# Repacking SBUF for the conditional ternary FFN: one more large slot, a shared half-size pool, borrowed scratch space, and the last result block kept in PSUM

A Trainium2 kernel in Tile, reviewed for correctness before it was run.

## The reference

~~~python
import numpy as np
import jax
import jax.numpy as jnp
def _softmax(x, axis=-1):
    return jax.nn.softmax(x, axis=axis)
def _gelu(x):
    return jax.nn.gelu(x, approximate=True)
def _silu(x):
    return jax.nn.silu(x)
def _sigmoid(x):
    return jax.nn.sigmoid(x)
def _layernorm(x, axis=-1, eps=1e-05):
    m = jnp.mean(x, axis=axis, keepdims=True)
    v = jnp.var(x, axis=axis, keepdims=True)
    return (x - m) / jnp.sqrt(v + eps)
def _scatter_add(tgt, idx, src, axis=0):
    return tgt.at[idx].add(src)
def _segment_sum(src, seg, n):
    return jax.ops.segment_sum(src, seg, n)
kernel_name = 'mk_adaln_ffn_d1_seqx_r4_644fcb'
def setup_inputs(seed: int=0):
    np.random.seed(seed)
    _w = jnp.asarray
    def _rec_inputs():
        import jax
        import jax.numpy as jnp
        _rk = jax.random.key(seed)
        x = -7.109e-05 + 0.9999 * jax.random.normal(jax.random.fold_in(_rk, 1), (128, 64, 512), jnp.float32)
        _lenS = 64 - jax.random.randint(jax.random.fold_in(_rk, 7), (128,), 0, max(1, 64 // 4) + 1, jnp.int32)
        _lenS2 = 64 - jax.random.randint(jax.random.fold_in(_rk, 8), (128,), 0, max(1, 64 // 4) + 1, jnp.int32)
        itok_B_1_198 = jax.random.randint(jax.random.fold_in(_rk, 11), (128,), 1, 199, jnp.int32)
        return (x, itok_B_1_198)
    x, itok_B_1_198 = _rec_inputs()
    def _L0_cond_setup():
        import jax, jax.numpy as jnp
        import numpy as np
        B, C, T = (128, 64, 512)
        S, D = (200, 64)
        key = jax.random.key(seed)
        k1, k2, k3 = jax.random.split(key, 3)
        x = jax.random.normal(k1, (B, C, T), dtype=jnp.float32)
        conditions = jax.random.randint(k2, (B,), 0, S, dtype=jnp.int64)
        weights = jax.random.normal(k3, (S, C, D), dtype=jnp.float32) / jnp.sqrt(jnp.float32(C))
        return {'x': x, 'conditions': conditions, 'weights': weights}
    _L0_cond_all = _L0_cond_setup()
    _L0_cond_in = {k: v for k, v in _L0_cond_all.items() if k in ('weights',)}
    del _L0_cond_all
    def _L0_ffn_setup():
        import jax, jax.numpy as jnp
        import numpy as np
        THRESHOLD = 0.05
        ACT_BITS = 4
        QMAX = 2 ** (ACT_BITS - 1) - 1
        EPS = 1e-08
        def ternarize(W, threshold):
            absW = jnp.abs(W)
            delta = threshold * jnp.max(absW)
            mask = absW > delta
            n = jnp.maximum(jnp.sum(mask), 1)
            alpha = jnp.sum(jnp.where(mask, absW, 0.0)) / n
            Wt = alpha * jnp.sign(W) * mask
            return W + jax.lax.stop_gradient(Wt - W)
        def ternary_linear(x, W, b, threshold=THRESHOLD):
            Wq = ternarize(W, threshold)
            return jnp.einsum('bsd,hd->bsh', x, Wq) + b
        def fp4_activation(x):
            scale = jnp.max(jnp.abs(x)) / QMAX + EPS
            q = jnp.clip(jnp.round(x / scale), -QMAX, QMAX) * scale
            return x + jax.lax.stop_gradient(q - x)
        key = jax.random.key(seed)
        k1, k2, k3, k4, k5 = jax.random.split(key, 5)
        B, S, D, H = (2, 1024, 512, 2048)
        x = jax.random.normal(k1, (B, S, D), dtype=jnp.float32)
        W1 = jax.random.normal(k2, (H, D), dtype=jnp.float32) * (1.0 / np.sqrt(D))
        b1 = jax.random.normal(k3, (H,), dtype=jnp.float32) * 0.02
        W2 = jax.random.normal(k4, (D, H), dtype=jnp.float32) * (1.0 / np.sqrt(H))
        b2 = jax.random.normal(k5, (D,), dtype=jnp.float32) * 0.02
        return {'x': x, 'W1': W1, 'b1': b1, 'W2': W2, 'b2': b2}
    _L0_ffn_all = _L0_ffn_setup()
    _L0_ffn_in = {k: v for k, v in _L0_ffn_all.items() if k in ('W1', 'b1', 'W2', 'b2')}
    del _L0_ffn_all
    return {'x': x, 'itok_B_1_198': itok_B_1_198, 'L0_cond_weights': _L0_cond_in['weights'], 'L0_ffn_W1': _L0_ffn_in['W1'], 'L0_ffn_b1': _L0_ffn_in['b1'], 'L0_ffn_W2': _L0_ffn_in['W2'], 'L0_ffn_b2': _L0_ffn_in['b2']}
def reference(x, itok_B_1_198, L0_cond_weights, L0_ffn_W1, L0_ffn_b1, L0_ffn_W2, L0_ffn_b2):
    import jax
    import jax.numpy as jnp
    def _L0_cond_ref(x, conditions, weights):
        import jax, jax.numpy as jnp
        import numpy as np
        B, C, T = (128, 64, 512)
        S, D = (200, 64)
        w = weights[conditions]
        return jnp.einsum('bct,bcd->bdt', x, w)
    def _L0_ffn_ref(x, W1, b1, W2, b2):
        import jax, jax.numpy as jnp
        import numpy as np
        THRESHOLD = 0.05
        ACT_BITS = 4
        QMAX = 2 ** (ACT_BITS - 1) - 1
        EPS = 1e-08
        def ternarize(W, threshold):
            absW = jnp.abs(W)
            delta = threshold * jnp.max(absW)
            mask = absW > delta
            n = jnp.maximum(jnp.sum(mask), 1)
            alpha = jnp.sum(jnp.where(mask, absW, 0.0)) / n
            Wt = alpha * jnp.sign(W) * mask
            return W + jax.lax.stop_gradient(Wt - W)
        def ternary_linear(x, W, b, threshold=THRESHOLD):
            Wq = ternarize(W, threshold)
            return jnp.einsum('bsd,hd->bsh', x, Wq) + b
        def fp4_activation(x):
            scale = jnp.max(jnp.abs(x)) / QMAX + EPS
            q = jnp.clip(jnp.round(x / scale), -QMAX, QMAX) * scale
            return x + jax.lax.stop_gradient(q - x)
        h = ternary_linear(x, W1, b1)
        h = jax.nn.gelu(h, approximate=False)
        y = ternary_linear(h, W2, b2)
        return fp4_activation(y)
    x = x + _L0_ffn_ref(_L0_cond_ref(x, itok_B_1_198, L0_cond_weights), L0_ffn_W1, L0_ffn_b1, L0_ffn_W2, L0_ffn_b2)
    return x
_drawn_inputs = setup_inputs
def setup_inputs(seed=0):
    import zlib
    import numpy as np
    out = dict(_drawn_inputs(seed))
    spreads = {}
    factors = {}
    for name, (base, spread) in spreads.items():
        noise = np.random.default_rng([zlib.crc32(name.encode()), seed]).standard_normal(out[name].shape)
        drawn = base * np.exp(spread * noise) if base else spread * noise
        out[name] = jnp.asarray(drawn.astype(out[name].dtype))
    for name, factor in factors.items():
        out[name] = (out[name] * factor).astype(out[name].dtype)
    return out
~~~

## The kernel before

This version passed the check below.

~~~python
from contextlib import ExitStack
import concourse.bass as bass
import concourse.tile as tile
from concourse import bass_isa, mybir
from concourse._compat import with_exitstack
from concourse.masks import make_identity
F32 = mybir.dt.float32
BF16 = mybir.dt.bfloat16
F32R = mybir.dt.float32r
F8 = mybir.dt.float8e4
I8 = mybir.dt.int8
I32 = mybir.dt.int32
AF = mybir.ActivationFunctionType
ALU = mybir.AluOpType
AX = mybir.AxisListType
PSUM = bass.MemoryType.PSUM
P = 128
THRESHOLD = 0.05
QMAX = 7.0
EPS = 1e-8
class InOrder:
    def __init__(self, tc, engine):
        self._tc, self._engine = tc, engine
    def __getattr__(self, name):
        make = getattr(self._engine, name)
        return lambda *args, **kw: self._tc.keep_in_program_order(make(*args, **kw))
@with_exitstack
def tile_cond_ternary_ffn(
    ctx: ExitStack,
    tc: tile.TileContext,
    x: bass.AP,
    conditions: bass.AP,
    weights: bass.AP,
    W1: bass.AP,
    b1: bass.AP,
    W2: bass.AP,
    b2: bass.AP,
    out: bass.AP,
):
    nc = tc.nc
    pe, act, dve, pool, sp = (
        InOrder(tc, e) for e in (nc.tensor, nc.scalar, nc.vector, nc.gpsimd, nc.sync)
    )
    B, C, T = x.shape
    S, _, D = weights.shape
    H = W1.shape[0]
    assert 2 * C == P and 2 * D == P and W1.shape[1] == T and C == D
    NT = T // P
    NH = H // P
    PAIRS = 4
    BLK = PAIRS * P
    NB = B // (2 * PAIRS)
    NG = 4
    GH = NH // NG
    WCH = GH * T
    LAG = 2
    const = ctx.enter_context(tc.tile_pool(name="const", bufs=1))
    big = ctx.enter_context(tc.tile_pool(name="big", bufs=21))
    gather = ctx.enter_context(tc.tile_pool(name="gather", bufs=2 * PAIRS))
    main = ctx.enter_context(ExitStack())
    hid = main.enter_context(tc.tile_pool(name="hid", bufs=3))
    wide = main.enter_context(tc.tile_pool(name="wide", bufs=3))
    ps_c = ctx.enter_context(tc.tile_pool(name="ps_c", bufs=2, space=PSUM))
    ps_h = ctx.enter_context(tc.tile_pool(name="ps_h", bufs=2, space=PSUM))
    ps_y = ctx.enter_context(tc.tile_pool(name="ps_y", bufs=1, space=PSUM))
    x_blk = x.rearrange("(n j p) c t -> n (p c) j t", j=PAIRS, p=2)
    out_blk = out.rearrange("(n j p) c t -> n (p c) j t", j=PAIRS, p=2)
    def load_x(n, pool=big, tag="big"):
        xt = pool.tile([P, PAIRS, T], F32, tag=tag, name=f"xt_{n}")
        for h in range(2):
            js = slice(h * PAIRS // 2, (h + 1) * PAIRS // 2)
            sp.dma_start(out=xt[:, js, :], in_=x_blk[n][:, js, :])
        return xt
    first = big.tile([P, 3, B], F32, tag="big", name="first")
    cond_i = first[:, 0, :].bitcast(I32)
    sp.dma_start(out=cond_i, in_=conditions.partition_broadcast(P))
    nat1, nat2 = [], []
    for g in range(NG):
        w = big.tile([P, GH, T], F32, tag="big", name=f"nat1_{g}")
        sp.dma_start(
            out=w, in_=W1[g * GH * P : (g + 1) * GH * P, :].rearrange("(k p) t -> p k t", p=P)
        )
        nat1.append(w)
    x_next = load_x(0)
    b1n = const.tile([NH, P], F32)
    sp.dma_start(out=b1n, in_=b1.rearrange("(k p) -> k p", p=P))
    for g in range(NG):
        w = big.tile([P, NT, GH * P], F32, tag="big", name=f"nat2_{g}")
        sp.dma_start(
            out=w,
            in_=W2[:, g * GH * P : (g + 1) * GH * P].rearrange("(i p) h -> p i h", p=P),
        )
        nat2.append(w)
    b2b = const.tile([P, T], F32)
    sp.dma_start(out=b2b, in_=b2.partition_broadcast(P))
    ident_b = const.tile([P, P], BF16)
    make_identity(nc, ident_b)
    ident_f = const.tile([P, P], F32)
    make_identity(nc, ident_f)
    ones_b = const.tile([P, T], BF16)
    pool.memset(ones_b, 1.0)
    ones_f = const.tile([P, P], F32)
    pool.memset(ones_f, 1.0)
    chan = const.tile([P, 1], I32)
    for h in range(2):
        pool.iota(chan[h * C : (h + 1) * C, :], pattern=[[0, 1]], base=0, channel_multiplier=1)
    chan_f = const.tile([P, 1], F32)
    dve.tensor_copy(chan_f, chan)
    rows = const.tile([P, B // 2], I32)
    cond_f = first[:, 1, :]
    dve.tensor_copy(cond_f, cond_i)
    wrap = first[:, 2, :]
    dve.tensor_scalar(wrap, cond_f, 0.0, float(S), ALU.is_lt, ALU.mult)
    dve.tensor_tensor(cond_f, cond_f, wrap, ALU.add)
    dve.tensor_scalar(cond_f, cond_f, 0.0, float(S - 1), ALU.max, ALU.min)
    cond_2 = cond_f.rearrange("p (j two) -> p j two", two=2)
    for h in range(2):
        half = slice(h * C, (h + 1) * C)
        dve.tensor_scalar(
            rows[half, :], cond_2[half, :, h], float(C), chan_f[half, :], ALU.mult, ALU.add
        )
    table = weights.rearrange("s c d -> (s c) d")
    diag = []
    for j in range(PAIRS):
        wd = const.tile([P, P], F32, tag=f"diag{j}", name=f"diag{j}")
        pool.memset(wd, 0.0)
        diag.append(wd)
    def fetch(n, j):
        pair = n * PAIRS + j
        wg = gather.tile([P, D], F32, tag="wg", name=f"wg_{pair}")
        pool.indirect_dma_start(
            out=wg[:, :],
            out_offset=None,
            in_=table,
            in_offset=bass.IndirectOffsetOnAxis(ap=rows[:, pair : pair + 1], axis=0),
        )
        return wg
    def place(j, wg):
        for h in range(2):
            half = slice(h * C, (h + 1) * C)
            pool.tensor_copy(diag[j][half, h * D : (h + 1) * D], wg[half, :])
    def parts(n):
        return [big.tile([P, NT, BLK], F32R, tag="big", name=f"x{k}_{n}") for k in range(2)]
    def split(src, hi, lo, engine=dve):
        act.copy(hi, src)
        engine.tensor_tensor(lo, src, hi, ALU.subtract)
    def mix(xt, j, pc):
        for c in range(NT):
            pe.matmul(
                out=pc[:, c, :],
                lhsT=xt[:, j, c * P : (c + 1) * P],
                rhs=diag[j],
                start=True,
                stop=True,
            )
    def condition(n, j, xt, two):
        pc = ps_c.tile([P, NT, P], F32, tag="pc", name=f"pc_{n}_{j}")
        mix(xt, j, pc)
        split(pc, *(t[:, :, j * P : (j + 1) * P] for t in two))
    w1t = big.tile([P, NH, NT, P], F8, tag="big", name="w1t")
    w2t = big.tile([P, NH, T], F8, tag="big", name="w2t")
    def spread(top1, out):
        wide_top = const.tile([P, P], F32, tag="wide_top", name=f"wide_{out.name}")
        dve.tensor_copy(wide_top, top1.to_broadcast([P, P]))
        tops = ps_c.tile([P, P], F32, tag="pc", name=f"tops_{out.name}")
        pe.transpose(tops, wide_top, ident_f)
        return tops
    def thresholds(w, top):
        top1 = const.tile([P, 1], F32, name=f"top1_{w}")
        dve.tensor_reduce(top1, top, AX.X, ALU.max)
        delta = const.tile([P, 1], F32, name=f"delta_{w}")
        tops = spread(top1, delta)
        yield
        dve.tensor_reduce(delta, tops, AX.X, ALU.max)
        dve.tensor_scalar(delta, delta, THRESHOLD, None, ALU.mult)
        minus = const.tile([P, 1], F32, name=f"minus_{w}")
        dve.tensor_scalar(minus, delta, -1.0, None, ALU.mult)
        yield delta, minus
    def alpha_of(w, sums, count):
        dve.tensor_scalar(count, count, 1.0, None, ALU.max)
        dve.reciprocal(count, count)
        alpha = const.tile([P, 1], F32, name=f"alpha_{w}")
        dve.tensor_tensor(alpha, sums, count, ALU.mult)
        return alpha
    def turn(dst, src, name):
        pt = ps_c.tile([P, len(src), NT, P], BF16, tag="pc", name=f"pt_{name}")
        for i, tiles in enumerate(src):
            for c, t in enumerate(tiles):
                pe.transpose(pt[:, i, c, :], t, ident_b)
        return lambda engine: (
            engine.copy(dst, pt, saturate=False)
            if engine is act
            else engine.tensor_copy(dst, pt, saturate=False)
        )
    def turn1(g, i, sign):
        hc = g * GH + 2 * i
        return turn(
            w1t[:, hc : hc + 2],
            [
                [sign[:, (2 * i + k) * T + c * P :][:, :P] for c in range(NT)]
                for k in range(2)
            ],
            f"1_{g}_{i}",
        )
    def turn2(g, i, sign):
        hc = g * GH + 2 * i
        return turn(
            w2t[:, hc : hc + 2].rearrange("p k (c d) -> p k c d", c=NT),
            [
                [sign[:, c * GH * P + (2 * i + k) * P :][:, :P] for c in range(NT)]
                for k in range(2)
            ],
            f"2_{g}_{i}",
        )
    def flat(w):
        return w.rearrange("p a b -> p (a b)")
    signs = [big.tile([P, 2, WCH], BF16, tag="big", name=f"signs_{i}") for i in range(2)]
    junk = big.tile([P, 2, WCH], BF16, tag="big", name="junk")
    above, above_last = junk[:, 0, :], junk[:, 1, :]
    top_1 = const.tile([P, NG], F32)
    sums1 = const.tile([P, NG], F32)
    def sign1(g):
        act.activation(signs[g // 2][:, g % 2, :], flat(nat1[g]), AF.Sign)
    def abs1(g):
        act.activation(flat(nat1[g]), flat(nat1[g]), AF.Abs)
    idle = ps_h.tile([P, T], F32, tag="ph", name="idle")
    for _ in range(64):
        pe.matmul(out=idle, lhsT=ones_b[:, :P], rhs=ones_b, start=True, stop=True)
    for g in range(NG):
        dve.tensor_reduce(
            top_1[:, g : g + 1], flat(nat1[g]), AX.X, ALU.max, apply_absolute_value=True
        )
    for g in range(NG):
        sign1(g)
        if g + 1 < NG:
            abs1(g)
    fetched = [fetch(0, j) for j in range(PAIRS)]
    for j in range(PAIRS):
        place(j, fetched[j])
    two_next = parts(0)
    pcs = []
    def mix0(j):
        pc = ps_y.tile([P, NT, P], F32, tag=f"py{j}", name=f"pc_0_{j}")
        mix(x_next, j, pc)
        act.copy(two_next[0][:, :, j * P : (j + 1) * P], pc)
        pcs.append(pc)
    find = thresholds("w1", top_1)
    next(find)
    mix0(0)
    delta1, minus1 = next(find)
    for j in range(1, PAIRS):
        mix0(j)
    tern1 = {}
    def mask1(g):
        both = big.tile([P, 2, WCH], BF16, tag="big", name=f"tern1_{g}")
        dve.tensor_scalar(both[:, 0, :], flat(nat1[g]), delta1, None, ALU.is_gt)
        tern1[g] = both
    def signed1(g):
        both = tern1[g]
        dve.tensor_tensor(
            both[:, 1, :], both[:, 0, :], signs[g // 2][:, g % 2, :], ALU.mult
        )
        return both[:, 1, :]
    def count1(g, number, first, final):
        for i in range(WCH // T):
            pe.matmul(
                out=number,
                lhsT=ones_b[:, :P],
                rhs=tern1[g][:, 0, i * T : (i + 1) * T],
                start=(first and i == 0),
                stop=(final and i == WCH // T - 1),
            )
    def above1(g):
        act.activation(
            above, flat(nat1[g]), AF.Relu, bias=minus1, accum_out=sums1[:, g : g + 1]
        )
    mask1(0)
    signed1(0)
    for j in range(PAIRS):
        part = slice(j * P, (j + 1) * P)
        dve.tensor_tensor(
            two_next[1][:, :, part], pcs[j], two_next[0][:, :, part], ALU.subtract
        )
    pb = ps_c.tile([P, NH], F32, tag="pc", name="pb")
    pe.transpose(pb, b1n, ident_f[:NH, :NH])
    b1t = const.tile([P, NH], F32)
    for i in range(2):
        turn1(0, i, tern1[0][:, 1, :])(act)
    dve.tensor_copy(b1t, pb)
    number = ps_y.tile([P, T], F32, tag="py3", name="number")
    count1(0, number, True, False)
    cond = {0: two_next}
    hidden = {}
    wide1 = {}
    wide2 = {}
    ypsum = {}
    ys = []
    ymax = const.tile([P, NB + 1, PAIRS], F32)
    alpha = {}
    def widen1(n, hc):
        w = wide.tile([P, NT, P], F32R, tag="w1f", name=f"w1f_{n}_{hc}")
        pool.tensor_copy(w, w1t[:, hc])
        wide1[n, hc] = w
    def widen2(n, hc):
        w = wide.tile([P, T], F32R, tag="w2f", name=f"w2f_{n}_{hc}")
        pool.tensor_copy(w, w2t[:, hc])
        wide2[n, hc] = w
    def layer1(n, hc, ph, pieces=1):
        w = wide1.pop((n, hc))
        for i in range(pieces):
            part = slice(i * BLK // pieces, (i + 1) * BLK // pieces)
            for c in range(NT):
                for k in range(2):
                    pe.matmul(
                        out=ph[:, part],
                        lhsT=w[:, c, :],
                        rhs=cond[n][k][:, c, part],
                        start=(c == 0 and k == 0),
                        stop=(c == NT - 1 and k == 1),
                    )
    def bend(n, hc, ph, two, hf, engine=dve):
        act.activation(hf, ph, AF.Gelu, bias=b1t[:, hc : hc + 1], scale=alpha[1])
        split(hf, *two, engine)
        hidden[n, hc] = two
    def layer2(n, hc, js=range(PAIRS)):
        two = hidden[n, hc]
        w = wide2[n, hc]
        if hc == 0:
            ypsum[n] = [
                ps_y.tile([P, T], F32, tag=f"py{j}", name=f"py{j}_{n}") for j in range(PAIRS)
            ]
        for j in js:
            for k in range(2):
                pe.matmul(
                    out=ypsum[n][j],
                    lhsT=two[k][:, j * P : (j + 1) * P],
                    rhs=w,
                    start=(hc == 0 and k == 0),
                    stop=(hc == NH - 1 and k == 1),
                )
    def result(n, j):
        if j == 0:
            ys.append(big.tile([P, PAIRS, T], F32, tag="big", name=f"y{n}"))
        dve.scalar_tensor_tensor(
            ys[n][:, j, :], ypsum[n][j], alpha[2], b2b, ALU.mult, ALU.add
        )
    def largest(n, j):
        dve.tensor_reduce(
            ymax[:, n, j : j + 1], ys[n][:, j, :], AX.X, ALU.max, apply_absolute_value=True
        )
    waiting = {}
    pairs0 = {}
    ring = big.tile([P, 4, BLK], F32, tag="big", name="ring")
    def early(hc):
        slot = hc % 5
        if slot < 2:
            ph = ps_h.tile([P, BLK], F32, tag="ph", name=f"ph_0_{hc}")
        else:
            ph = ps_y.tile([P, BLK], F32, tag=f"py{slot - 2}", name=f"ph_0_{hc}")
        layer1(0, hc, ph, 2 if hc == 0 else 1)
        waiting[hc] = ph
    def early_bend(hc):
        if hc % 2 == 0:
            pairs0[hc // 2] = big.tile([P, 2, 2, BLK], F32R, tag="big", name=f"h_{hc}")
        h = pairs0[hc // 2]
        bend(
            0,
            hc,
            waiting.pop(hc),
            [h[:, hc % 2, k, :] for k in range(2)],
            ring[:, hc % 4, :],
            pool if hc % 2 == 0 and hc < 10 else dve,
        )
    def alpha_1():
        total = ps_c.tile([P, NG], F32, tag="pc", name="total1")
        pe.matmul(out=total, lhsT=ones_f, rhs=sums1, start=True, stop=True)
        count = const.tile([P, 1], F32, name="count1")
        dve.tensor_reduce(count, number, AX.X, ALU.add)
        count_last = const.tile([P, 1], F32, name="count1_last")
        dve.tensor_reduce(count_last, number_last, AX.X, ALU.add)
        kept = const.tile([P, 1], F32, name="kept1")
        dve.tensor_reduce(kept, total, AX.X, ALU.add)
        dve.scalar_tensor_tensor(kept, count, delta1, kept, ALU.mult, ALU.add)
        dve.tensor_tensor(count, count, count_last, ALU.add)
        alpha[1] = alpha_of("w1", kept, count)
    top_2 = const.tile([P, NG], F32)
    delta = []
    signs2 = {}
    sums2 = const.tile([P, 2, NG], F32)
    def largest2(g):
        dve.tensor_reduce(
            top_2[:, g : g + 1], flat(nat2[g]), AX.X, ALU.max, apply_absolute_value=True
        )
    def signed2(g):
        delta2, minus2 = delta
        both = big.tile([P, 2, WCH], BF16, tag="big", name=f"tern2_{g}")
        signs2[g] = both
        dve.tensor_scalar(both[:, 0, :], flat(nat2[g]), minus2, None, ALU.is_lt)
        yield
        dve.scalar_tensor_tensor(
            both[:, 1, :], flat(nat2[g]), delta2, both[:, 0, :], ALU.is_gt, ALU.subtract
        )
        yield
    def sum2(g):
        both = signs2[g]
        act.activation(
            both[:, 0, :], both[:, 1, :], AF.Square, accum_out=sums2[:, 1, g : g + 1]
        )
        dve.tensor_tensor_reduce(
            out=flat(nat2[g]),
            in0=flat(nat2[g]),
            in1=both[:, 1, :],
            scale=1.0,
            scalar=0.0,
            op0=ALU.mult,
            op1=ALU.add,
            accum_out=sums2[:, 0, g : g + 1],
        )
    def alpha_2():
        total = ps_c.tile([P, 2, NG], F32, tag="pc", name="total2")
        pe.matmul(
            out=total.rearrange("p a g -> p (a g)"),
            lhsT=ones_f,
            rhs=sums2.rearrange("p a g -> p (a g)"),
            start=True,
            stop=True,
        )
        both = const.tile([P, 2], F32, name="both2")
        dve.tensor_reduce(both, total, AX.X, ALU.add)
        alpha[2] = alpha_of("w2", both[:, 0:1], both[:, 1:2])
    widen1(0, 0)
    mask1(1)
    signed1(1)
    mask1(2)
    abs1(3)
    mask1(3)
    above1(0)
    above1(1)
    early(0)
    widen1(0, 1)
    early(1)
    widen1(0, 2)
    turn1(1, 0, tern1[1][:, 1, :])(act)
    above1(2)
    dve.tensor_tensor_reduce(
        out=above_last,
        in0=flat(nat1[3]),
        in1=tern1[3][:, 0, :],
        scale=1.0,
        scalar=0.0,
        op0=ALU.mult,
        op1=ALU.add,
        accum_out=sums1[:, 3:4],
    )
    count1(1, number, False, False)
    early(2)
    widen1(0, 3)
    turn1(1, 1, tern1[1][:, 1, :])(act)
    count1(2, number, False, True)
    number_last = ps_c.tile([P, T], F32, tag="pc", name="number_last")
    count1(3, number_last, True, True)
    signed1(2)
    alpha_1()
    early(3)
    widen1(0, 4)
    puts = {5: turn1(2, 0, tern1[2][:, 1, :])}
    early(4)
    widen1(0, 5)
    largest2(0)
    early_bend(0)
    x_next = load_x(1)
    two_next = parts(1)
    fetched = []
    find = thresholds("w2", top_2)
    made = {}
    def put(key):
        puts.pop(key)(act)
    def ahead(hc):
        if hc == 5:
            puts[6] = turn1(2, 1, tern1[2][:, 1, :])
        if hc in (10, 11):
            puts[hc] = turn1(3, hc - 10, tern1[3][:, 1, :])
        if hc == 15:
            puts["2a"] = turn2(0, 0, signs2[0][:, 1, :])
    def behind(hc):
        if hc in (5, 6, 10, 11):
            put(hc)
        if hc in (5, 6, 8):
            largest2({5: 1, 6: 2, 8: 3}[hc])
        if hc == 7:
            signed1(3)
        if hc == 10:
            next(find)
        if hc == 11:
            delta.extend(next(find))
            made[0] = signed2(0)
            next(made[0])
        if hc == 12:
            next(made[0])
        if 5 <= hc < 5 + PAIRS:
            fetched.append(fetch(1, hc - 5))
        if 10 <= hc < 10 + PAIRS:
            place(hc - 10, fetched[hc - 10])
        if hc == 15:
            put("2a")
    for hc in range(5, NH):
        ahead(hc)
        early(hc)
        if hc + 1 < NH:
            widen1(0, hc + 1)
        early_bend(hc - 4)
        behind(hc)
    turned = turn2(0, 1, signs2[0][:, 1, :])
    widen2(0, 0)
    widen2(0, 1)
    early_bend(NH - 4)
    turned(act)
    made[1] = signed2(1)
    next(made[1])
    early_bend(NH - 3)
    next(made[1])
    early_bend(NH - 2)
    early_bend(NH - 1)
    for hc in range(NH - LAG):
        if hc + 2 < NH - LAG:
            widen2(0, hc + 2)
        layer2(0, hc)
        g, i = divmod(hc, GH)
        if g + 1 < NG and i in (1, 2):
            turn2(g + 1, i - 1, signs2[g + 1][:, 1, :])(act)
        if g + 2 < NG:
            if i == 0:
                made[g + 2] = signed2(g + 2)
            if i in (0, 2):
                next(made[g + 2])
        if hc in (1, 3, 5, 7):
            condition(1, hc // 2, x_next, two_next)
        if 8 <= hc < 8 + NG:
            sum2(hc - 8)
    cond[1] = two_next
    widen1(1, 0)
    widen2(0, NH - LAG)
    steps = [(n, hc) for n in range(NB) for hc in range(NH)]
    again = []
    for s in range(NH, len(steps)):
        n, hc = steps[s]
        if s + 1 < len(steps):
            widen1(*steps[s + 1])
        widen2(*steps[s + 1 - LAG])
        if n + 1 < NB:
            if hc == 0:
                x_next = load_x(n + 1)
                two_next = parts(n + 1)
                fetched = []
            if 2 <= hc < 2 + PAIRS:
                fetched.append(fetch(n + 1, hc - 2))
            if 7 <= hc < 7 + PAIRS:
                place(hc - 7, fetched[hc - 7])
        if n == NB - 1 and hc in (2, 3, NH - 1):
            again.append(load_x(len(again)))
        ph = ps_h.tile([P, BLK], F32, tag="ph", name=f"ph_{n}_{hc}")
        layer1(n, hc, ph)
        bend(
            n,
            hc,
            ph,
            [hid.tile([P, BLK], F32R, tag=f"h{k}", name=f"h{k}_{n}_{hc}") for k in range(2)],
            hid.tile([P, BLK], F32, tag="hf", bufs=2, name=f"hf_{n}_{hc}"),
        )
        if n + 1 < NB and 8 <= hc < 8 + PAIRS:
            condition(n + 1, hc - 8, x_next, two_next)
            cond[n + 1] = two_next
        if hc == LAG:
            for j in range(PAIRS):
                largest(n - 1, j)
        if s == len(steps) - 1:
            break
        if s == NH + 1:
            alpha_2()
        layer2(*steps[s - LAG])
        if steps[s - LAG][1] == NH - 1:
            for j in range(PAIRS):
                result(n - 1, j)
    n = NB - 1
    widen2(n, NH - 1)
    for _ in range(2):
        again.append(load_x(len(again)))
    dve.tensor_reduce(
        ymax[:, NB, 0:1], ymax[:, : NB - 1].rearrange("p n j -> p (n j)"), AX.X, ALU.max
    )
    for j in range(PAIRS):
        for hc in range(NH - 1 - LAG, NH):
            layer2(n, hc, [j])
        result(n, j)
        largest(n, j)
    ymax1 = const.tile([P, 1], F32)
    dve.tensor_reduce(
        ymax1, ymax.rearrange("p n j -> p (n j)")[:, n * PAIRS : NB * PAIRS + 1], AX.X, ALU.max
    )
    scale = const.tile([P, 1], F32, name="scale")
    tops = spread(ymax1, scale)
    dve.tensor_reduce(scale, tops, AX.X, ALU.max)
    dve.tensor_scalar(scale, scale, 1.0 / QMAX, EPS, ALU.mult, ALU.add)
    inverse = const.tile([P, 1], F32)
    dve.reciprocal(inverse, scale)
    main.close()
    last = ctx.enter_context(tc.tile_pool(name="last", bufs=3))
    for _ in range(3):
        again.append(load_x(len(again), last, "xt"))
    AHEAD = len(again)
    for n in range(NB):
        while len(again) < min(AHEAD + 3 * n // 2, NB):
            again.append(load_x(len(again)))
        xf = again[n].rearrange("p j t -> p (j t)")
        yf = ys[n].rearrange("p j t -> p (j t)")
        for h in range(2):
            half = slice(h * PAIRS * T // 2, (h + 1) * PAIRS * T // 2)
            js = slice(h * PAIRS // 2, (h + 1) * PAIRS // 2)
            q = last.tile([P, PAIRS * T // 2], I8, tag="q", name=f"q_{n}_{h}")
            act.activation(q, yf[:, half], AF.Identity, scale=inverse)
            dve.scalar_tensor_tensor(
                yf[:, half], q, scale, xf[:, half], ALU.mult, ALU.add
            )
            pool.dma_start(out=out_blk[n][:, js, :], in_=ys[n][:, js, :])
_INS = [
    "x",
    "itok_B_1_198",
    "L0_cond_weights",
    "L0_ffn_W1",
    "L0_ffn_b1",
    "L0_ffn_W2",
    "L0_ffn_b2",
]
def kernel(**inputs):
    import numpy as np
    import concourse.bacc as bacc
    from concourse.bass_utils import run_bass_kernel_spmd
    nc = bacc.Bacc("TRN2", target_bir_lowering=False, num_devices=1)
    arrays, args = {}, []
    for name in _INS:
        a = np.ascontiguousarray(inputs[name])
        arrays[f"in_{name}"] = a
        args.append(
            nc.dram_tensor(
                f"in_{name}", a.shape, mybir.dt.from_np(a.dtype), kind="ExternalInput"
            ).ap()
        )
    shape = inputs["x"].shape
    args.append(nc.dram_tensor("out_0", shape, F32, kind="ExternalOutput").ap())
    with tile.TileContext(nc) as tc:
        tile_cond_ternary_ffn(tc, *args)
    r = run_bass_kernel_spmd(nc, [arrays], core_ids=[0])
    return r.results[0]["out_0"]
~~~

## The change

The change makes room in SBUF so that more blocks of `x` can be prefetched before the final residual pass. The `hid`, `wide` and `last` pools give way to one pool, `half`, of six 4 KiB slots plus a 22nd `big` slot, and small scratch tiles move into space that is idle at that moment. Near the end, the F8 weight tables receive blocks 3 and 4 of `x` as their quarters are used up, and the last block's `y` stays in PSUM. Results should be unchanged, with a shorter tail.

~~~diff
--- before.py
+++ after.py
@@ -54,26 +54,26 @@
     GH = NH // NG
     WCH = GH * T
     LAG = 2
     const = ctx.enter_context(tc.tile_pool(name="const", bufs=1))
-    big = ctx.enter_context(tc.tile_pool(name="big", bufs=21))
-    gather = ctx.enter_context(tc.tile_pool(name="gather", bufs=2 * PAIRS))
-    main = ctx.enter_context(ExitStack())
-    hid = main.enter_context(tc.tile_pool(name="hid", bufs=3))
-    wide = main.enter_context(tc.tile_pool(name="wide", bufs=3))
+    big = ctx.enter_context(tc.tile_pool(name="big", bufs=22))
+    gather = ctx.enter_context(tc.tile_pool(name="gather", bufs=PAIRS))
+    half = ctx.enter_context(tc.tile_pool(name="half", bufs=6))
     ps_c = ctx.enter_context(tc.tile_pool(name="ps_c", bufs=2, space=PSUM))
     ps_h = ctx.enter_context(tc.tile_pool(name="ps_h", bufs=2, space=PSUM))
     ps_y = ctx.enter_context(tc.tile_pool(name="ps_y", bufs=1, space=PSUM))
     x_blk = x.rearrange("(n j p) c t -> n (p c) j t", j=PAIRS, p=2)
     out_blk = out.rearrange("(n j p) c t -> n (p c) j t", j=PAIRS, p=2)
-    def load_x(n, pool=big, tag="big"):
-        xt = pool.tile([P, PAIRS, T], F32, tag=tag, name=f"xt_{n}")
+    def pair_of_pairs(h):
+        return slice(h * PAIRS // 2, (h + 1) * PAIRS // 2)
+    def load_x(n):
+        xt = big.tile([P, PAIRS, T], F32, tag="big", name=f"xt_{n}")
         for h in range(2):
-            js = slice(h * PAIRS // 2, (h + 1) * PAIRS // 2)
+            js = pair_of_pairs(h)
             sp.dma_start(out=xt[:, js, :], in_=x_blk[n][:, js, :])
         return xt
-    first = big.tile([P, 3, B], F32, tag="big", name="first")
-    cond_i = first[:, 0, :].bitcast(I32)
+    first = big.tile([P, 5, max(B, P)], F32, tag="big", name="first")
+    cond_i = first[:, 0, :B].bitcast(I32)
     sp.dma_start(out=cond_i, in_=conditions.partition_broadcast(P))
     nat1, nat2 = [], []
     for g in range(NG):
         w = big.tile([P, GH, T], F32, tag="big", name=f"nat1_{g}")
@@ -81,9 +81,9 @@
             out=w, in_=W1[g * GH * P : (g + 1) * GH * P, :].rearrange("(k p) t -> p k t", p=P)
         )
         nat1.append(w)
     x_next = load_x(0)
-    b1n = const.tile([NH, P], F32)
+    b1n = first[:NH, 4, :P]
     sp.dma_start(out=b1n, in_=b1.rearrange("(k p) -> k p", p=P))
     for g in range(NG):
         w = big.tile([P, NT, GH * P], F32, tag="big", name=f"nat2_{g}")
         sp.dma_start(
@@ -96,9 +96,9 @@
     ident_b = const.tile([P, P], BF16)
     make_identity(nc, ident_b)
     ident_f = const.tile([P, P], F32)
     make_identity(nc, ident_f)
-    ones_b = const.tile([P, T], BF16)
+    ones_b = const.tile([P, P], BF16)
     pool.memset(ones_b, 1.0)
     ones_f = const.tile([P, P], F32)
     pool.memset(ones_f, 1.0)
     chan = const.tile([P, 1], I32)
@@ -106,26 +106,29 @@
         pool.iota(chan[h * C : (h + 1) * C, :], pattern=[[0, 1]], base=0, channel_multiplier=1)
     chan_f = const.tile([P, 1], F32)
     dve.tensor_copy(chan_f, chan)
     rows = const.tile([P, B // 2], I32)
-    cond_f = first[:, 1, :]
+    cond_f = first[:, 1, :B]
     dve.tensor_copy(cond_f, cond_i)
-    wrap = first[:, 2, :]
+    wrap = first[:, 2, :B]
     dve.tensor_scalar(wrap, cond_f, 0.0, float(S), ALU.is_lt, ALU.mult)
     dve.tensor_tensor(cond_f, cond_f, wrap, ALU.add)
     dve.tensor_scalar(cond_f, cond_f, 0.0, float(S - 1), ALU.max, ALU.min)
     cond_2 = cond_f.rearrange("p (j two) -> p j two", two=2)
+    def half_of(h):
+        return slice(h * C, (h + 1) * C)
     for h in range(2):
-        half = slice(h * C, (h + 1) * C)
         dve.tensor_scalar(
-            rows[half, :], cond_2[half, :, h], float(C), chan_f[half, :], ALU.mult, ALU.add
+            rows[half_of(h), :],
+            cond_2[half_of(h), :, h],
+            float(C),
+            chan_f[half_of(h), :],
+            ALU.mult,
+            ALU.add,
         )
     table = weights.rearrange("s c d -> (s c) d")
-    diag = []
-    for j in range(PAIRS):
-        wd = const.tile([P, P], F32, tag=f"diag{j}", name=f"diag{j}")
-        pool.memset(wd, 0.0)
-        diag.append(wd)
+    diag = const.tile([P, PAIRS, P], F32)
+    pool.memset(diag, 0.0)
     def fetch(n, j):
         pair = n * PAIRS + j
         wg = gather.tile([P, D], F32, tag="wg", name=f"wg_{pair}")
         pool.indirect_dma_start(
@@ -136,10 +139,9 @@
         )
         return wg
     def place(j, wg):
         for h in range(2):
-            half = slice(h * C, (h + 1) * C)
-            pool.tensor_copy(diag[j][half, h * D : (h + 1) * D], wg[half, :])
+            pool.tensor_copy(diag[half_of(h), j, h * D : (h + 1) * D], wg[half_of(h), :])
     def parts(n):
         return [big.tile([P, NT, BLK], F32R, tag="big", name=f"x{k}_{n}") for k in range(2)]
     def split(src, hi, lo, engine=dve):
         act.copy(hi, src)
@@ -148,29 +150,29 @@
         for c in range(NT):
             pe.matmul(
                 out=pc[:, c, :],
                 lhsT=xt[:, j, c * P : (c + 1) * P],
-                rhs=diag[j],
+                rhs=diag[:, j, :],
                 start=True,
                 stop=True,
             )
     def condition(n, j, xt, two):
         pc = ps_c.tile([P, NT, P], F32, tag="pc", name=f"pc_{n}_{j}")
         mix(xt, j, pc)
         split(pc, *(t[:, :, j * P : (j + 1) * P] for t in two))
     w1t = big.tile([P, NH, NT, P], F8, tag="big", name="w1t")
+    w1t_f = w1t.rearrange("p h c k -> p h (c k)")
     w2t = big.tile([P, NH, T], F8, tag="big", name="w2t")
-    def spread(top1, out):
-        wide_top = const.tile([P, P], F32, tag="wide_top", name=f"wide_{out.name}")
+    def spread(top1, out, wide_top):
         dve.tensor_copy(wide_top, top1.to_broadcast([P, P]))
         tops = ps_c.tile([P, P], F32, tag="pc", name=f"tops_{out.name}")
         pe.transpose(tops, wide_top, ident_f)
         return tops
-    def thresholds(w, top):
+    def thresholds(w, top, room):
         top1 = const.tile([P, 1], F32, name=f"top1_{w}")
         dve.tensor_reduce(top1, top, AX.X, ALU.max)
         delta = const.tile([P, 1], F32, name=f"delta_{w}")
-        tops = spread(top1, delta)
+        tops = spread(top1, delta, room)
         yield
         dve.tensor_reduce(delta, tops, AX.X, ALU.max)
         dve.tensor_scalar(delta, delta, THRESHOLD, None, ALU.mult)
         minus = const.tile([P, 1], F32, name=f"minus_{w}")
@@ -223,10 +225,11 @@
         act.activation(signs[g // 2][:, g % 2, :], flat(nat1[g]), AF.Sign)
     def abs1(g):
         act.activation(flat(nat1[g]), flat(nat1[g]), AF.Abs)
     idle = ps_h.tile([P, T], F32, tag="ph", name="idle")
+    pool.memset(above[:, :T], 1.0)
     for _ in range(64):
-        pe.matmul(out=idle, lhsT=ones_b[:, :P], rhs=ones_b, start=True, stop=True)
+        pe.matmul(out=idle, lhsT=ones_b, rhs=above[:, :T], start=True, stop=True)
     for g in range(NG):
         dve.tensor_reduce(
             top_1[:, g : g + 1], flat(nat1[g]), AX.X, ALU.max, apply_absolute_value=True
         )
@@ -243,9 +246,9 @@
         pc = ps_y.tile([P, NT, P], F32, tag=f"py{j}", name=f"pc_0_{j}")
         mix(x_next, j, pc)
         act.copy(two_next[0][:, :, j * P : (j + 1) * P], pc)
         pcs.append(pc)
-    find = thresholds("w1", top_1)
+    find = thresholds("w1", top_1, first[:, 3, :P])
     next(find)
     mix0(0)
     delta1, minus1 = next(find)
     for j in range(1, PAIRS):
@@ -264,9 +267,9 @@
     def count1(g, number, first, final):
         for i in range(WCH // T):
             pe.matmul(
                 out=number,
-                lhsT=ones_b[:, :P],
+                lhsT=ones_b,
                 rhs=tern1[g][:, 0, i * T : (i + 1) * T],
                 start=(first and i == 0),
                 stop=(final and i == WCH // T - 1),
             )
@@ -297,13 +300,18 @@
     ys = []
     ymax = const.tile([P, NB + 1, PAIRS], F32)
     alpha = {}
     def widen1(n, hc):
-        w = wide.tile([P, NT, P], F32R, tag="w1f", name=f"w1f_{n}_{hc}")
+        w = w1f0[:, hc % 4] if n == 0 else w1f[:, hc % 2]
         pool.tensor_copy(w, w1t[:, hc])
         wide1[n, hc] = w
     def widen2(n, hc):
-        w = wide.tile([P, T], F32R, tag="w2f", name=f"w2f_{n}_{hc}")
+        if n == 0 and hc < NH - LAG:
+            w = w2f0[:, hc % 4]
+        elif n == NB - 1 and hc == NH - 1:
+            w = w1f[:, 0].rearrange("p c h -> p (c h)")
+        else:
+            w = w2f[:, hc % 2]
         pool.tensor_copy(w, w2t[:, hc])
         wide2[n, hc] = w
     def layer1(n, hc, ph, pieces=1):
         w = wide1.pop((n, hc))
@@ -427,8 +435,9 @@
         )
         both = const.tile([P, 2], F32, name="both2")
         dve.tensor_reduce(both, total, AX.X, ALU.add)
         alpha[2] = alpha_of("w2", both[:, 0:1], both[:, 1:2])
+    w1f0 = big.tile([P, 4, NT, P], F32R, tag="big", name="w1f0")
     widen1(0, 0)
     mask1(1)
     signed1(1)
     mask1(2)
@@ -470,9 +479,9 @@
     early_bend(0)
     x_next = load_x(1)
     two_next = parts(1)
     fetched = []
-    find = thresholds("w2", top_2)
+    find = thresholds("w2", top_2, above.bitcast(F32)[:, :P])
     made = {}
     def put(key):
         puts.pop(key)(act)
     def ahead(hc):
@@ -510,8 +519,9 @@
             widen1(0, hc + 1)
         early_bend(hc - 4)
         behind(hc)
     turned = turn2(0, 1, signs2[0][:, 1, :])
+    w2f0 = big.tile([P, 4, T], F32R, tag="big", name="w2f0")
     widen2(0, 0)
     widen2(0, 1)
     early_bend(NH - 4)
     turned(act)
@@ -537,17 +547,27 @@
             condition(1, hc // 2, x_next, two_next)
         if 8 <= hc < 8 + NG:
             sum2(hc - 8)
     cond[1] = two_next
+    w1f = half.tile([P, 2, NT, P], F32R, tag="half", name="w1f")
+    w2f = half.tile([P, 2, T], F32R, tag="half", name="w2f")
+    hf = half.tile([P, 2, BLK], F32, tag="half", name="hf")
     widen1(1, 0)
     widen2(0, NH - LAG)
     steps = [(n, hc) for n in range(NB) for hc in range(NH)]
     again = []
+    dying = [flat(t).bitcast(F32).rearrange("p (j t) -> p j t", j=PAIRS) for t in (w1t_f, w2t)]
+    def lend(t, n, hc):
+        if n == NB - 1 and hc % (NH // PAIRS) == NH // PAIRS - 1:
+            j = hc // (NH // PAIRS)
+            sp.dma_start(out=dying[t][:, j, :], in_=x_blk[3 + t][:, j, :])
     for s in range(NH, len(steps)):
         n, hc = steps[s]
         if s + 1 < len(steps):
             widen1(*steps[s + 1])
+            lend(0, *steps[s + 1])
         widen2(*steps[s + 1 - LAG])
+        lend(1, *steps[s + 1 - LAG])
         if n + 1 < NB:
             if hc == 0:
                 x_next = load_x(n + 1)
                 two_next = parts(n + 1)
@@ -555,19 +575,14 @@
             if 2 <= hc < 2 + PAIRS:
                 fetched.append(fetch(n + 1, hc - 2))
             if 7 <= hc < 7 + PAIRS:
                 place(hc - 7, fetched[hc - 7])
-        if n == NB - 1 and hc in (2, 3, NH - 1):
-            again.append(load_x(len(again)))
+        if n == NB - 1 and hc < 3:
+            again.append(load_x(hc))
         ph = ps_h.tile([P, BLK], F32, tag="ph", name=f"ph_{n}_{hc}")
         layer1(n, hc, ph)
-        bend(
-            n,
-            hc,
-            ph,
-            [hid.tile([P, BLK], F32R, tag=f"h{k}", name=f"h{k}_{n}_{hc}") for k in range(2)],
-            hid.tile([P, BLK], F32, tag="hf", bufs=2, name=f"hf_{n}_{hc}"),
-        )
+        two = half.tile([P, 2, BLK], F32R, tag="half", name=f"h_{n}_{hc}")
+        bend(n, hc, ph, [two[:, k, :] for k in range(2)], hf[:, hc % 2, :])
         if n + 1 < NB and 8 <= hc < 8 + PAIRS:
             condition(n + 1, hc - 8, x_next, two_next)
             cond[n + 1] = two_next
         if hc == LAG:
@@ -582,47 +597,64 @@
             for j in range(PAIRS):
                 result(n - 1, j)
     n = NB - 1
     widen2(n, NH - 1)
+    lend(1, n, NH - 1)
+    again += [t for t in dying]
     for _ in range(2):
         again.append(load_x(len(again)))
     dve.tensor_reduce(
         ymax[:, NB, 0:1], ymax[:, : NB - 1].rearrange("p n j -> p (n j)"), AX.X, ALU.max
     )
     for j in range(PAIRS):
         for hc in range(NH - 1 - LAG, NH):
             layer2(n, hc, [j])
-        result(n, j)
-        largest(n, j)
+        y = ypsum[n][j]
+        dve.scalar_tensor_tensor(y, y, alpha[2], b2b, ALU.mult, ALU.add)
+        dve.tensor_reduce(
+            ymax[:, n, j : j + 1], y, AX.X, ALU.max, apply_absolute_value=True
+        )
     ymax1 = const.tile([P, 1], F32)
     dve.tensor_reduce(
         ymax1, ymax.rearrange("p n j -> p (n j)")[:, n * PAIRS : NB * PAIRS + 1], AX.X, ALU.max
     )
     scale = const.tile([P, 1], F32, name="scale")
-    tops = spread(ymax1, scale)
+    tops = spread(ymax1, scale, diag[:, 0, :])
     dve.tensor_reduce(scale, tops, AX.X, ALU.max)
     dve.tensor_scalar(scale, scale, 1.0 / QMAX, EPS, ALU.mult, ALU.add)
     inverse = const.tile([P, 1], F32)
     dve.reciprocal(inverse, scale)
-    main.close()
-    last = ctx.enter_context(tc.tile_pool(name="last", bufs=3))
-    for _ in range(3):
-        again.append(load_x(len(again), last, "xt"))
-    AHEAD = len(again)
+    halves = []
+    for i in range(6):
+        m, h = len(again) + i // 2, i % 2
+        xt = half.tile([P, PAIRS // 2, T], F32, tag="half", name=f"xt_{m}_{h}")
+        sp.dma_start(out=xt, in_=x_blk[m][:, pair_of_pairs(h), :])
+        halves.append(xt)
+    xs = [[xt[:, pair_of_pairs(h), :] for h in range(2)] for xt in again]
+    xs += [halves[i : i + 2] for i in (0, 2, 4)]
+    quant = flat(diag).bitcast(I8).rearrange("p (k t) -> p k t", k=PAIRS)
+    AHEAD = len(xs)
     for n in range(NB):
-        while len(again) < min(AHEAD + 3 * n // 2, NB):
-            again.append(load_x(len(again)))
-        xf = again[n].rearrange("p j t -> p (j t)")
-        yf = ys[n].rearrange("p j t -> p (j t)")
+        while len(xs) < min(AHEAD + 3 * n // 2, NB):
+            xt = load_x(len(xs))
+            xs.append([xt[:, pair_of_pairs(h), :] for h in range(2)])
         for h in range(2):
-            half = slice(h * PAIRS * T // 2, (h + 1) * PAIRS * T // 2)
-            js = slice(h * PAIRS // 2, (h + 1) * PAIRS // 2)
-            q = last.tile([P, PAIRS * T // 2], I8, tag="q", name=f"q_{n}_{h}")
-            act.activation(q, yf[:, half], AF.Identity, scale=inverse)
-            dve.scalar_tensor_tensor(
-                yf[:, half], q, scale, xf[:, half], ALU.mult, ALU.add
-            )
-            pool.dma_start(out=out_blk[n][:, js, :], in_=ys[n][:, js, :])
+            q = quant[:, h * PAIRS // 2 : (h + 1) * PAIRS // 2, :]
+            if n < NB - 1:
+                y = res = ys[n][:, pair_of_pairs(h), :]
+                act.activation(flat(q), flat(y), AF.Identity, scale=inverse)
+                dve.scalar_tensor_tensor(
+                    flat(y), flat(q), scale, flat(xs[n][h]), ALU.mult, ALU.add
+                )
+            else:
+                res = xs[n][h]
+                for k in range(PAIRS // 2):
+                    y = ypsum[n][h * PAIRS // 2 + k]
+                    act.activation(q[:, k, :], y, AF.Identity, scale=inverse)
+                    dve.scalar_tensor_tensor(
+                        res[:, k, :], q[:, k, :], scale, res[:, k, :], ALU.mult, ALU.add
+                    )
+            pool.dma_start(out=out_blk[n][:, pair_of_pairs(h), :], in_=res)
 _INS = [
     "x",
     "itok_B_1_198",
     "L0_cond_weights",
~~~

## The check

The check is the build for the chip, then a run in the instruction-level simulator with its race detector on. The run must end, and the outputs must be finite and agree with the reference within bounds. The ways it can end:

A. it passes
B. a data race: two accesses to the same memory (SBUF, PSUM or DRAM) that nothing orders, a PSUM bank conflict among them
C. a semaphore race: a wait that different increments can meet, or an increment or clear that is not ordered with a wait and can change what the wait sees
D. deadlock or hang: instructions wait on each other for ever, whether the build finds the cycle, the simulator stops, or the run times out
E. NaN or inf turns up in an output or on the way
F. wrong values: finite, but they differ from the reference by more than the check allows
G. a read of memory that was never written or still holds another tile's data, or an access out of bounds
H. the build refuses the kernel: no space, an operand or instruction that the hardware rules do not allow, or a check of the builder such as low-precision accumulation
I. the chip stops the program with an error

## The review, before the run

**SBUF space.** `big` takes 22 × 8192 = 180224 B per partition, `half` 6 × 4096 = 24576 and `gather` 4 × 256 = 1024.

`const` holds about 6240 B in its larger tiles (`b2b` and `diag` 2048 each, identities, ones, `rows`, `ymax`, `b1t`). About 21 small tiles padded to 32 B add 672. The sum is about 212736 B against 208 KiB = 212992. It fits by roughly 256 B, less whatever the builder reserves. This is the thinnest margin in the change.

**Slots of `big`.**
- In setup, `junk` is now taken early by `pool.memset(above[:, :T], 1.0)`, and `first` lives until `pe.transpose(pb, b1n, ...)`.
- The layer-2 loop of block 0 peaks at 20: four `nat2`, `xt_1`, `w1t`, `w2t`, `w2f0`, seven `h`, three `tern2`, two parts of block 1.
- At n=14, hc=8 there are 2 tables, 14 `ys`, 2+2 parts and `xt_15`: 21.
- At n=15, hc=2 there are 2 tables, 15 `ys`, 2 parts and 3 prefetches: exactly 22.
- The next two loads take the slots of `x0_15` and `x1_15`, released by the last `layer1`.
- In the final loop at most 3n//2 loads are drawn against 2n slots freed while loads remain. No cycle.

**Slots of `half`.** `w1f`, `w2f` and `hf` stay resident, which leaves three. With `LAG` 2, `h_{s-2}`, `h_{s-1}` and `h_s` are live together: three. The six `halves` loads follow the last readers of all six.

**Two-deep weights.** `widen2` at step s writes the parity last read by `layer2(steps[s-3])`, issued at step s-1. `widen1(s+1)` follows `layer1(s-1)`. The tail needs hc 13, 14 and 15 together. They sit in `w2f[:,1]`, `w2f[:,0]` and `w1f[:,0]`, the last of which is free after `layer1(15,14)`. Every dependency points backwards in program order.

**Lent tables.** `w1t[:, hc]` is 512 B, so hc 4j..4j+3 covers bytes 2048j to 2048j+2047, exactly `dying[t][:, j, :]` in F32. `lend` runs after the `widen` of hc 4j+3 in block 15, and the call for (15,15) of `w2t` follows the loop. Only Tile's tracked WAR between the pool read and the `sp` DMA orders the two. That needs the overlap to be seen across the F8-to-F32 `bitcast`. Blocks 3 and 4 land at indices 3 and 4 of `again`, then 5 and 6, then 7 to 9 in `halves`.

**Size-changing `bitcast`.** The earlier version only used a same-size view (I32 on F32). This one uses F8 to F32, BF16 to F32 and F32 to I8. All have contiguous last dimensions and whole-word lengths: 8192 F8 become 2048 F32, and 512 F32 become 2048 I8.

**Last block in PSUM.** `dve.scalar_tensor_tensor(y, y, alpha[2], b2b, ...)` has one PSUM input and an F32 output, both of which the Trainium skill's PSUM page allows. PE writes bank `py{j+1}` while DVE works on `py{j}`. No later tile takes a `py` tag, so the values survive until ACT quantises them.

**`diag` reuse.** Its last matmul read is in block 14. It then holds the broadcast maximum, then I8 `quant`. ACT needs `inverse`, which already depends on the transpose that read `diag[:, 0, :]`. The halves of `quant` alternate by `h`, with WAR tracked.

**Other checks.**
- `gather` at four buffers suffices, because all four `place` calls precede the next block's first `fetch`.
- `first` rows 0 to 4 do not overlap, and every region read was written.
- `ymax` columns 60 to 63 are filled by the tail's reduces, and column 64 by the reduce over blocks 0 to 14, whose last inputs `largest(14, j)` writes at n=15, hc=2.
- The old local name `half` is gone from the loops, so the pool is not shadowed.
- Arithmetic and rounding are unchanged.

The place that deserves least trust is the SBUF total, with the mixed-size views next.

Chances: A 76%, B 4%, C 1%, D 4%, E 1%, F 2%, G 2%, H 9%, I 1%.

Forecast: A

## The result

The version passed the check. It also gave the right result on a Trainium2 chip.

## Which parts matter

Each of these was run through the same check:

- the change without its part at lines 168 to 247 (from `def thresholds(w, top):`) of the kernel before: was refused by the build ("AssertionError: matmul output free dimension mismatch: expected 128 (rhs free dimension), but got 512 /   line 682, in kernel: tile_cond_ternary_ffn(tc, *args) /   line 230, in tile_cond_ternary_ffn: pe.matmul(out=idle, lhsT=ones_b[:, :P], rhs=ones_b, start=True, stop=True)")

## Why

The version built, ran without a reported race and matched the reference, so it held. The reasons below come from the code. Apart from the run under "Coupled edit", the slips are not run.

**Slots of `big`.** The tightest place is block 15 after hc = 2. There are two F8 tables, 15 `ys` (`result(n - 1, j)` for block 14 runs at hc = 1), two parts of block 15 and three loads from `if n == NB - 1 and hc < 3`, which makes 22 of 22. The two `load_x` calls after the loop come later in the code than `layer1(15, 15)`, the last reader of both parts, so holders precede waiters. A fourth load inside block 15 would have to wait for those parts. On the SP queue it would hold up whatever `sp` work follows it, such as a later `lend`.

**Slots of `half`.** `w1f`, `w2f` and `hf` keep three slots and `h_s` rotates over the other three. `h_s` takes the slot of `h_{s-3}`, whose `layer2` was issued in step s-1. The six `halves` come after every last reader of the pool.

**Two-deep weights.** In the loop, `w2f[:, hc % 2]` at step s replaces the tile that `layer2(steps[s-3])` read in step s-1. The tail is different: the `break` leaves hc 13, 14 and 15 unread together. The branch `elif n == NB - 1 and hc == NH - 1:` puts hc 15 into `w1f[:, 0]`, last read by `layer1(15, 14)`. Without that branch hc 15 would overwrite hc 13 in `w2f[:, 1]` before its matmuls, giving finite wrong values.

**Lent tables.** Four hc of 512 F8 bytes are 2048 bytes, exactly one `dying[t][:, j, :]` of 512 F32. Each `lend` follows the `widen` of the quarter's last hc. `lend(1, *steps[s + 1 - LAG])` reaches only (15, 14), so `lend(1, n, NH - 1)` after the loop fills the last quarter of block 4. Omitting it would leave weight bytes there to be added as `x`. The pool read and the SP DMA see the same bytes through different dtypes. The race detector reported nothing, so the two accesses were ordered in that build; the run does not show through which dependence.

**Last block in PSUM.** `result` is not called for block 15, so `ys` has 15 entries and `if n < NB - 1:` keeps the index in range. The four `py` banks get no later tile, and `spread` uses a `pc` bank. `ymax` columns 60 to 64 are written before the final reduce.

**`diag` as scratch.** Its last matmul read is in `condition(15, ...)`, run in block 14. `quant` is written by ACT using `inverse`, which depends on the transpose that read `diag[:, 0, :]`.

**Coupled edit.** `ones_b` shrank from `[P, T]` to `[P, P]`. The idle matmul needs a 512-wide `rhs`, so it now reads `above[:, :T]`, which `pool.memset(above[:, :T], 1.0)` fills first. The run that restored the old text of lines 168 to 247, from `def thresholds(w, top):`, was refused: "matmul output free dimension mismatch: expected 128 (rhs free dimension), but got 512". That run decides this one dependence and no more, because the build stopped there.

**Not settled.** The pass shows that SBUF sufficed, but not by how many bytes; the 256 B margin is a hand count. No run removed the tail branch, the final `lend` or a slot.

## On a chip

The result states that the version also gave the right result on a Trainium2 chip, so the question is answered for the run made there. A simulator pass alone is not a run on the chip, where the Trainium skill's page "PSUM — Partial Sum Buffer" says PSUM bank collisions are neither arbitrated nor stalled; the check's race detector looks for such conflicts, but in the simulator. Nothing shown tells how many chip runs were made or what speed was gained.

## The review in hindsight

The forecast was right. What decided it was counting slots at the fullest trip (22 of 22 in block 15 at hc = 2) and finding that each waiter stands later in the code than the last reader of the slot it takes. The tail placement of hc 13, 14 and 15, and the byte match between four F8 chunks and one F32 quarter, closed two possible sources of wrong values.

There is one small gap. The review mentions `pool.memset(above[:, :T], 1.0)` only as an early claim on a slot. It never says that narrowing `ones_b` to `[P, P]` obliged the idle matmul's `rhs` to change; the `[:, :P]` slices in its `lhsT` and in `count1` would have stayed valid. The partial run shows that this pairing was needed for the build.

The largest failing chance, 9% on H, rested on the SBUF total and the mixed-size `bitcast` views; both were accepted. The review's estimate of the margin remains unconfirmed.

## What to carry to other kernels

When a constant tile is shrunk to save space, list every instruction that reads it and check the free dimension of each operand: here one unchanged reader was enough for the build to refuse the kernel. When a buffer is cut to two deep, work out the loop's exit separately, since a `break` can leave more items live than any steady trip. When dead tables are reused as load targets, check that each lent piece covers exactly the bytes whose readers come earlier in the code, that something makes the load wait for those readers, and that the last piece, which may fall outside the loop, is lent too.
